# A change to a kernel

A Trainium2 kernel in raw Bass. Each change is traced through the code before it is run; then its result is given, and at the end why.

## The inputs

From the reference program:

~~~python
kernel_name = 'mk_gps_d1_gnn_r32_90b7ad'
~~~

The reference program's inputs, by name, type and shape:

~~~text
x: float32 [3125, 256]
src: int32 [50000]
dst: int32 [50000]
L0_gnn_W1: float32 [256, 512]
L0_gnn_b1: float32 [512]
L0_gnn_g1: float32 [512]
L0_gnn_bt1: float32 [512]
L0_gnn_W2: float32 [512, 256]
L0_gnn_b2: float32 [256]
L0_gnn_g2: float32 [256]
L0_gnn_bt2: float32 [256]
L0_gnn_eps_gin: float32 []
L0_mix_Wq: float32 [4, 256, 256]
L0_mix_Wk: float32 [4, 256, 256]
L0_mix_Wv: float32 [4, 256, 256]
L0_mix_Wo: float32 [4, 256, 256]
L0_mix_bo: float32 [4, 256]
L0_mix_ln1_g: float32 [4, 256]
L0_mix_ln1_b: float32 [4, 256]
L0_mix_W1: float32 [4, 256, 1024]
L0_mix_b1: float32 [4, 1024]
L0_mix_W2: float32 [4, 1024, 256]
L0_mix_b2: float32 [4, 256]
L0_mix_ln2_g: float32 [4, 256]
L0_mix_ln2_b: float32 [4, 256]
L0_ffn_router_w: float32 [8, 256]
L0_ffn_w1: float32 [8, 256, 256]
L0_ffn_b1: float32 [8, 256]
L0_ffn_w2: float32 [8, 256, 256]
L0_ffn_b2: float32 [8, 256]
~~~

## The kernel

This version passes the check below. Parts that the changes do not touch are left out, as marked.

~~~python
from contextlib import ExitStack
import concourse.bass as bass
from concourse import mybir
F32 = mybir.dt.float32
F16 = mybir.dt.float16
I32 = mybir.dt.int32
U32 = mybir.dt.uint32
ALU = mybir.AluOpType
ACT = mybir.ActivationFunctionType
AX = mybir.AxisListType.X
ds = bass.ds
N, D, L, E = 3125, 256, 4, 8
P = 128
TT = 125
TG = 5
GT = TT * TG
NG = N // GT
NT = N // TT
KC = D // P
FF = 4 * D
FC = FF // P
HEADS, DH = 8, 32
SCALE = DH ** -0.25
EPS = 1e-5
EDGES = 50000
ER = EDGES // TT
# ... lines 27 to 32 stand in the diff
GF = 2 * D
GC = GF // P
W_UP = 64.0
K_UP = 256.0
C_DOWN = 1.0 / (W_UP * K_UP)
PARTS = ((0, 375), (375, 250))
PAIRS = ((0, 250), (250, 250), (500, 125))
PASSES = ((0, 0), (0, 1), (1, 0))
QV0, K0, WO0, WA = 0, KC * 2 * D, KC * 3 * D, 2050
W10, W20, WB = 0, KC * FF, 4100
WAS, WBS = WA // NG, WB // NG
NPRM = 6 * KC + FC
MWC = 8195
MWS = MWC // NG
def build(nc, a):
    ctx = ExitStack()
    with ctx:
# ... lines 50 to 53 left out
        X = sb("X", [TT, NT * D], F32)
        Z = sb("Z", [TT, (NT + 1) * D], F32)
        ft32 = sb("FT", [P, KC * N], F32)[:, :]
        FT = ft32.bitcast(F16).rearrange("p (s c n) -> p s c n", s=2, c=KC)
        KV = sb("KV", [P, 12800], F32)
# ... lines 59 to 63 left out
        H1 = sb("H1", [TT, TG, D], F32)
# ... lines 65 to 72 left out
        PR0 = sb("PR0", [P, 2 * KC], F32)
# ... lines 74 to 76 left out
        EXPO = sb("EXPO", [P, 8], F32)
# ... lines 78 to 85 left out
        KSG = sb("KSG", [P, KC, 3], F32)
# ... lines 87 to 98 left out
        DSTI, DSTF = KV[:TT, 0:ER].bitcast(I32), KV[:TT, ER:2 * ER]
        EDGI = hid32[:, 2750:2750 + NT + 1].bitcast(I32)
        EDGF = sb("EDGF", [P, NT + 1], F32)[:, :]
        JUNK = KV[:TT, 2 * ER:2 * ER + NT * ER].rearrange("p (t n) -> p t n", t=NT)
        ONES = hid32[:, 2800:2800 + P]
        CNT = sb("CNT", [TT, NT + 1], F32)
# ... lines 105 to 126 left out
        GPR = sb("GPR", [P, 3 * GC + 3 * KC], F32)
# ... lines 128 to 133 left out
        BVE = sb("BVE", [P, 4, GC], F32)
# ... lines 135 to 141 left out
        LG = Z[:, 0:NT * E].rearrange("p (t e) -> p t e", e=E)
        RT = Z[:, NT * E:9 * NT * E].rearrange("p (k t e) -> p k t e", k=8, e=E)
        RM = Z[:, 2000:2000 + 6 * NT].rearrange("p (k t) -> p k t", k=6)
        R8 = sb("R8", [TT, E], F32)
        R8I = sb("R8I", [TT, E], I32)
        CB = Z[:, 9 * NT * E:10 * NT * E].rearrange("p (t e) -> p t e", e=E)
# ... lines 148 to 152 left out
        PT = ctx.enter_context(nc.psum_tensor("PT", [P, 2, 512], F32))
        TM = ctx.enter_context(nc.psum_tensor("TM", [P, 2, 512], F32))
        KTP = [b.rearrange("p b c -> p (b c)")[:TT, :TG * P].rearrange("p (j c) -> p j c", j=TG)
               for b in (FFP[:, 0:2, :], FFP[:, 2:4, :])]
        class Unit:
            def __init__(self, k):
                self.ST = sb(f"ST{k}", [TT, TG, 6], F32)
                self.MV = sb(f"MV{k}", [TT, TG, 2], F32)
                self.VE = sb(f"VE{k}", [TT, TG], F32)
                self.RS = sb(f"RS{k}", [TT, TG], F32)
                self.MR = sb(f"MR{k}", [TT, TG], F32)
                self.stats = sem(f"ln{k}_stats")
                self.moments = sem(f"ln{k}_moments")
                self.scales = sem(f"ln{k}_scales")
                self.h = sem(f"ln{k}_h")
                self.turned = sem(f"ln{k}_turned")
                self.hi = sem(f"ln{k}_hi")
                self.lo = sem(f"ln{k}_lo")
        UX, U1, U2, U3 = Unit("x"), Unit("1"), Unit("2"), Unit("3")
        names = """edge_consts list_step bn_step x_loaded xn_hl_hi xn_hl_lo xn_stored z_init ctx_scl fac ctx_turned k_sum consts consts0 prm0_loaded prm_loaded wa_loaded wa_used wa_split wb_loaded wb_used wb_split k_mm k_max v_hi q_max qv_mm qv_evac q_exp q_sum q_rinv q_norm q_turned q_hi q_lo ke ke_turned kt_hi kt_lo ctx_zero ctx_mm ctx_acc ctx_lo m_mm m_hi m_lo ao_mm ao_evac f1_mm g_hi g_lo f2_mm f2_evac eps_ready out_stored xhl_free held dst_loaded cnt cnt_mm g_list list_ready consts1 bias_step oh_loc oh_done agg_mm agg_add gw_loaded zs z_turned zt t_mm t_evac t_stat bn_mv bn_b xhl_loaded xhl_used th_relu th_hi th_lo y_mm y_evac y_stat r_relu r_turned x1 x_in_loaded x_in_used x_plus mw_loaded mw_used mw_split rw_lo x_tok log_mm log rt comb cbg cb_turned ct cb_mm cb_add e1_mm eg_hi eg_lo e2_mm e_out""".split()
        S = {n: sem(n) for n in names}
        idx_loaded = [sem(f"idx_loaded{u}") for u in range(RING)]
        gathered = [sem(f"gathered{u}") for u in range(RING)]
        block = ctx.enter_context(nc.Block())
        def by_twos(engine, body):
            with engine.Fori(0, NG // 2) as i:
                for u in range(2):
                    body(2 * i + u, u, False)
            body(NG - 1, (NG - 1) % 2, True)
        def hold(engine, semaphore, value):
            engine.wait_ge(semaphore, value)
            engine.sem_inc(S["held"], 1)
        def xt(t):
            return X[:, ds(t * D, D)]
        def ft(part, k, off, w):
            return FT[:, part, k, ds(off, w)]
        @block.sync
        def _(sp):
            sp.dma_start(X[:, 0:TG * D].rearrange("p (j d) -> p j d", j=TG),
                         a["x"][0:GT, :].rearrange("(j p) d -> p j d", j=TG)).then_inc(S["x_loaded"], 16)
            sp.dma_start(DSTI, a["dst"]).then_inc(S["dst_loaded"], 16)
            sp.dma_start(PR0[:, :], a["prm0"]).then_inc(S["prm0_loaded"], 16)
            sp.dma_start(EPSB[:, 0:1], a["eps"].broadcast_to([TT, 1])).then_inc(S["prm0_loaded"], 16)
            sp.dma_start(BSF, a["bias"]).then_inc(S["prm0_loaded"], 16)
            sp.sem_inc(S["xhl_free"], 1)
            def load_x(g):
                sp.dma_start(X[:, ds(g * (TG * D), TG * D)].rearrange("p (j d) -> p j d", j=TG),
                             a["x"].rearrange("(g j p) d -> g p j d", g=NG, j=TG)[ds(g, 1)]
                             .rearrange("a p j d -> p (a j) d")).then_inc(S["x_loaded"], 16)
            def load_wa0(g):
                sp.wait_ge(S["wa_used"], g + 1)
                sp.dma_start(STA[:, :], a["wa"][0, :, ds(g, 1), :].rearrange("p a c -> p (a c)"))\
                    .then_inc(S["wa_loaded"], 16)
            def store_xn(g):
                sp.wait_ge(S["xn_hl_lo"], g + 1)
                sp.dma_start(a["xn_hl"].rearrange("(g j p) d -> g p j d", g=NG, j=TG)[ds(g, 1)]
                             .rearrange("a p j d -> p (a j) d"), XHL).then_inc(S["xn_stored"], 16)
                sp.wait_ge(S["xn_stored"], 16 * g + 16)
                sp.sem_inc(S["xhl_free"], 1)
            load_wa0(0)
            with sp.Fori(0, NG - 1) as g:
                sp.wait_ge(S["x_loaded"], 16 * g + 16)
                load_x(g + 1)
            with sp.Fori(0, NG - 1) as g:
# ... lines 217 to 228 left out
            with sp.Fori(0, L) as l:
# ... lines 230 to 232 left out
                def load_wb(l, g):
                    sp.wait_ge(S["wb_used"], l * NG + g + 1)
                    sp.dma_start(STB[:, :], a["wb"][ds(l, 1), :, ds(g, 1), :].rearrange("b p a c -> p (b a c)"))\
                        .then_inc(S["wb_loaded"], 16)
                load_wb(l, 0)
                edges_of(l * NG, range(EXTRA, RING))
                with sp.Fori(1, NG) as g:
                    load_wb(l, g)
                def next_wa(l, g):
                    sp.wait_ge(S["wa_used"], l * NG + g + NG + 1)
                    sp.dma_start(STA[:, :], a["wa"][ds(l + 1, 1), :, ds(g, 1), :].rearrange("b p a c -> p (b a c)"))\
                        .then_inc(S["wa_loaded"], 16)
                with sp.Fori(0, NG - 1) as g:
# ... lines 246 to 249 left out
            sp.wait_ge(S["f2_evac"], L * NG * TG + 1)
            sp.dma_start(GW1, a["gw1"]).then_inc(S["gw_loaded"], 16)
            sp.dma_start(GPR[:, :], a["gprm"]).then_inc(S["gw_loaded"], 16)
            sp.dma_start(RWF[:, 0, :], a["rw"]).then_inc(S["gw_loaded"], 16)
            sp.dma_start(EB1[:, :], a["eb1"]).then_inc(S["gw_loaded"], 16)
            sp.dma_start(EB2, a["eb2"]).then_inc(S["gw_loaded"], 16)
            with sp.Fori(0, NG) as g:
                sp.wait_ge(S["x_in_used"], g + 1)
                sp.dma_start(XIN[:, :, :], a["x"].rearrange("(g j p) d -> g p j d", g=NG, j=TG)[ds(g, 1)]
                             .rearrange("a p j d -> p (a j) d")).then_inc(S["x_in_loaded"], 16)
            sp.wait_ge(S["x_plus"], NG)
            def load_xn(g, u):
                sp.wait_ge(S["xhl_used"], g + 1)
                sp.wait_ge(S["xhl_loaded"], 16 * g + 16)
                sp.dma_start(XHL2[u], a["xn_hl"].rearrange("(g j p) d -> g p j d", g=NG, j=TG)[ds(g, 1)]
                             .rearrange("a p j d -> p (a j) d")).then_inc(S["xhl_loaded"], 16)
            sp.sem_inc(S["xhl_loaded"], 16)
            by_twos(sp, lambda g, u, last: load_xn(g, u))
            with sp.Fori(0, NG) as g:
                sp.wait_ge(S["mw_used"], g + 1)
                sp.dma_start(STM, a["mw"][:, ds(g, 1), :].rearrange("p a c -> p (a c)")).then_inc(S["mw_loaded"], 16)
            with sp.Fori(0, NG) as g:
                sp.wait_ge(S["e_out"], g * (E * TG) + E * TG + 1)
                sp.dma_start(a["out"].rearrange("(g j p) d -> g p j d", g=NG, j=TG)[ds(g, 1)].rearrange("a p j d -> p (a j) d"),
                             X[:, ds(g * (TG * D), TG * D)].rearrange("p (j d) -> p j d", j=TG))\
                    .then_inc(S["out_stored"], 16)
            sp.wait_ge(S["out_stored"], 16 * NG)
        @block.gpsimd
        def _(pool):
            pool.sem_inc(S["wa_used"], 1)
# ... lines 280 to 285 stand in the diff
            pool.memset(SELF, W_UP).then_inc(S["consts0"], 1)
            pool.iota(KIDI[:, :], pattern=[[P, 2]], base=0, channel_multiplier=1).then_inc(S["consts0"], 1)
            pool.iota(IOTI, pattern=[[1, TT]], base=0, channel_multiplier=0).then_inc(S["consts0"], 1)
            pool.iota(R8I[:, :], pattern=[[-1, E]], base=E, channel_multiplier=0).then_inc(S["consts0"], 1)
            pool.iota(EDGI, pattern=[[TT, NT + 1]], base=0, channel_multiplier=0).then_inc(S["consts0"], 1)
            pool.wait_ge(S["consts0"], 8)
# ... lines 292 to 304 stand in the diff
            pool.affine_select(out=SELF, in_=SELF, compare_op=ALU.is_ge, fill=0.0, base=1,
                               pattern=[[2, L], [0, TT]], channel_multiplier=-1).then_inc(S["consts1"], 1)
            hold(pool, S["consts1"], 1)
            pool.tensor_copy(SEL[:, :, :], SELF).then_inc(S["consts"], 1)
            pool.affine_select(out=heads, in_=heads, compare_op=ALU.is_ge, fill=0.0, base=DH - 1,
                               pattern=[[DH, P // DH], [0, DH]], channel_multiplier=-1).then_inc(S["consts"], 1)
            pool.tensor_copy(KIDX[:, 0, :], KIDI[:, :]).then_inc(S["consts"], 1)
            pool.tensor_copy(IOTA[:, :], IOTI).then_inc(S["consts"], 1)
            pool.tensor_copy(R8[:, :], R8I[:, :]).then_inc(S["consts"], 1)
            pool.memset(Z[:, NT * D:(NT + 1) * D], 0.0).then_inc(S["consts"], 1)
            pool.memset(ONES, 1.0).then_inc(S["consts"], 1)
# ... lines 316 to 328 stand in the diff
                pool.wait_ge(S["wa_split"], 3 * i + 2)
                pool.tensor_tensor(WAs[:, 1, ds(g * WAS, WAS)], STA[:, :], WAs[:, 0, ds(g * WAS, WAS)],
                                   ALU.subtract).then_inc(S["wa_split"], 1)
                hold(pool, S["wa_split"], 3 * i + 3)
                pool.sem_inc(S["wa_used"], 1)
            def split_b(i, g):
                hold(pool, S["wb_split"], 3 * i + 1)
                pool.tensor_scalar(STB[:, :], STB[:, :], W_UP, 0.0, ALU.mult, ALU.add).then_inc(S["wb_split"], 1)
                pool.wait_ge(S["wb_split"], 3 * i + 2)
                pool.tensor_tensor(WBs[:, 1, ds(g * WBS, WBS)], STB[:, :], WBs[:, 0, ds(g * WBS, WBS)],
# ... lines 339 to 345 stand in the diff
                split_a(g, g)
            rstd(U1, NG - 1)
            split_a(NG - 1, NG - 1)
            def gathers(n, slots):
                for r in slots:
                    pool.wait_ge(idx_loaded[r], 16 * n + 16)
                    hold(pool, S["agg_mm"], n * RING + r + 1)
                    for c in range(EC):
                        pool.indirect_dma_start(
                            out=GAT[:, r, c, :], out_offset=None, in_=a["xn_hl"],
                            in_offset=bass.IndirectOffsetOnAxis(ap=IDXR[:, r, 2 * c:2 * c + 1].bitcast(U32), axis=0))\
                            .then_inc(gathered[r], 16)
            hold(pool, S["xn_stored"], 16 * NG)
            gathers(0, range(EXTRA))
            with pool.Fori(0, L) as l:
                def phase_a(g):
                    n = l * NG + g
                    pool.wait_ge(S["q_turned"], n * 3 + 1)
                    for j in range(TG):
                        pool.wait_ge(S["q_rinv"], 2 * n + (1 if j < 3 else 2))
                        pool.tensor_tensor(QN[:, j, :].rearrange("p (h c) -> p h c", h=HEADS),
                                           QS[:, j, :].rearrange("p (h c) -> p h c", h=HEADS),
                                           RINV[:, j, :].unsqueeze(2).to_broadcast([TT, HEADS, DH]), ALU.mult)\
                            .then_inc(S["q_norm"], 1)
                    split_b(n, g)
                phase_a(0)
                with pool.Fori(1, NG) as g:
                    phase_a(g)
                gathers(l * NG, range(EXTRA, 4))
                rstd(U2, l * NG)
                gathers(l * NG, range(4, RING))
                with pool.Fori(0, NG - 1) as g:
                    n = l * NG + g
                    gathers(n + 1, range(0, 4))
                    rstd(U2, n + 1)
                    gathers(n + 1, range(4, RING))
                    rstd(U1, n + NG)
# ... lines 383 to 385 left out
                rstd(U1, l * NG + 2 * NG - 1)
            def bn_scales(i, chunks, g0, b0):
                pool.wait_ge(S["bn_mv"], (GC, GC + KC)[i])
                pool.tensor_scalar(BVE[:, 0, :chunks], BMV[:, :chunks, 1], 1.0, EPS, ALU.mult, ALU.add).then_inc(S["bn_step"], 1)
                pool.wait_ge(S["bn_step"], 4 * i + 1)
                pool.tensor_tensor(BVE[:, 1, :chunks], BVE[:, 0, :chunks], EXPO[:, :chunks], ALU.pow).then_inc(S["bn_step"], 1)
                pool.wait_ge(S["bn_step"], 4 * i + 2)
                pool.tensor_tensor(BVE[:, 2, :chunks], BVE[:, 1, :chunks], GPR[:, g0:g0 + chunks], ALU.mult).then_inc(S["bn_step"], 1)
                pool.wait_ge(S["bn_step"], 4 * i + 3)
                pool.tensor_tensor(BVE[:, 0, :chunks], BVE[:, 2, :chunks], BMV[:, :chunks, 0], ALU.mult).then_inc(S["bn_step"], 1)
                pool.wait_ge(S["bn_step"], 4 * i + 4)
                pool.tensor_tensor(BVE[:, 3, :chunks], GPR[:, b0:b0 + chunks], BVE[:, 0, :chunks], ALU.subtract).then_inc(S["bn_b"], 1)
            pool.wait_ge(S["gw_loaded"], 80)
            pool.tensor_scalar(RWF[:, 1, :], RWF[:, 0, :], W_UP, 0.0, ALU.mult, ALU.add).then_inc(S["rw_lo"], 1)
            pool.wait_ge(S["rw_lo"], 1)
            pool.tensor_copy(RW[:, 0, :], RWF[:, 1, :]).then_inc(S["rw_lo"], 1)
            pool.wait_ge(S["rw_lo"], 2)
            pool.tensor_tensor(RW[:, 1, :], RWF[:, 1, :], RW[:, 0, :], ALU.subtract).then_inc(S["rw_lo"], 1)
            hold(pool, U1.h, (L + 1) * NT)
            pool.sem_inc(S["x_in_used"], 1)
            with pool.Fori(0, NG) as g:
                xg = X[:, ds(g * TG * D, TG * D)].rearrange("p (j d) -> p j d", j=TG)
                pool.wait_ge(S["x_in_loaded"], 16 * g + 16)
                pool.tensor_tensor(xg, xg, XIN[:, :, :], ALU.add).then_inc(S["x_plus"], 1)
                hold(pool, S["x_plus"], g + 1)
                pool.sem_inc(S["x_in_used"], 1)
            bn_scales(0, GC, GC, 2 * GC)
            bn_scales(1, KC, 3 * GC + KC, 3 * GC + 2 * KC)
            def add_tokens(g):
                xg = X[:, ds(g * TG * D, TG * D)].rearrange("p (j d) -> p j d", j=TG)
                pool.wait_ge(U3.h, (g + 1) * TG)
                pool.tensor_tensor(xg, xg, H1[:, :, :], ALU.add).then_inc(S["x_tok"], 1)
            rstd(U3, 0)
            with pool.Fori(1, NG) as g:
                add_tokens(g - 1)
                rstd(U3, g)
            add_tokens(NG - 1)
        @block.tensor
        def _(pe):
            pe.sem_inc(S["q_turned"], 1)
            pe.sem_inc(S["ke_turned"], 2)
            pe.sem_inc(S["ctx_mm"], 2)
            for c in ("y_mm", "cb_mm"):
                pe.sem_inc(S[c], 1)
            pe.sem_inc(S["r_turned"], 1)
            pe.sem_inc(S["z_turned"], 1)
            pe.sem_inc(S["agg_mm"], RING)
            for U in (U1, U2, U3):
                pe.sem_inc(U.turned, 1)
            def turn(U, u, H, free, pairs=(0, 1, 2)):
                for i in pairs:
                    off, w = PAIRS[i]
                    pe.wait_ge(U.h, u * TG + (2 * i + 2 if i < 2 else TG))
                    if i in free:
                        pe.wait_ge(*free[i])
                    for t in range(w // TT):
                        for c in range(KC):
                            last = pe.transpose(PT[:, i % 2, c * 250 + t * TT:c * 250 + (t + 1) * TT],
                                                H[:, 2 * i + t, c * P:(c + 1) * P], IDF[:TT, :TT])
                    last.then_inc(U.turned, 1)
            def mm3(out, lhs, rhs, chunks, more=False):
                for k in range(chunks):
                    for s, (x, y) in enumerate(PASSES):
                        last = pe.matmul(out, lhs(x, k), rhs(y, k), start=(k == 0 and s == 0),
                                         stop=(not more and k == chunks - 1 and s == len(PASSES) - 1))
                return last
            pe.wait_ge(S["consts"], 10)
# ... lines 453 to 462 stand in the diff
                                 start=False, stop=True)
            def k_product(l, g, n):
                pe.wait_ge(U1.lo, 3 * n + 4)
                pe.wait_ge(S["kt_lo"], KC * n + KC)
                for m in range(KC):
                    for p, (off, w) in enumerate(PARTS):
                        mm3(FFP[:, 2 * m + p, :w],
                            lambda x, k: WAs[:, x, K0 + k * D + m * P:K0 + k * D + (m + 1) * P],
                            lambda y, k: ft(y, k, g * GT + off, w), KC).then_inc(S["k_mm"], 1)
            def qv_product(l, g, n, tiles=range(TG)):
                for j in tiles:
                    if j != 1:
                        pe.wait_ge(S["qv_evac"], n * TG + 1 + (j - 1 if j else 0))
                    mm3(TM[:TT, j % 2, :], lambda x, k: ft(x, k, g * GT + j * TT, TT),
                        lambda y, k: WAs[:, y, QV0 + k * 2 * D:QV0 + (k + 1) * 2 * D], KC).then_inc(S["qv_mm"], 1)
            def turn_q(n, pairs=(0, 1, 2)):
                for i in pairs:
                    off, w = PAIRS[i]
                    pe.wait_ge(S["q_norm"], n * TG + (2 * i + 2 if i < 2 else TG) + 1)
                    if i != 1:
                        pe.wait_ge(S["q_lo"], n * 3 + 1 + (1 if i else 0))
# ... lines 484 to 487 left out
                    last.then_inc(S["q_turned"], 1)
            def attention_out(l, g, n, first, second):
                for j in range(TG):
                    if j == 0:
                        pe.wait_ge(*first)
                        pe.wait_ge(S["q_lo"], 3 * n + 4)
                    if j == 1:
                        pe.wait_ge(*second)
                    if j > 1:
                        pe.wait_ge(S["ao_evac"], n * TG + j)
                    mm3(TM[:TT, j % 2, :D], lambda x, k: ft(x, k, g * GT + j * TT, TT),
                        lambda y, k: M[:, y, k, :], KC, more=True)
                    bias(TM[:TT, j % 2, :D], l, 0).then_inc(S["ao_mm"], 1)
            def aggregate(n, u, free):
                pe.wait_ge(S["oh_done"], n * RING + u + 1)
# ... lines 503 to 635 left out
            def gnn2(g, u, last_group):
                for m in range(KC):
                    for p, (off, w) in enumerate(PARTS):
# ... lines 639 to 647 left out
                        tiles = range(off // TT, (off + w) // TT)
# ... lines 649 to 726 left out
            def expert_group(g, last):
# ... lines 728 to 735 left out
                with pe.Fori(1, E // 2 - 1) as h:
# ... lines 737 to 742 left out
            pe.wait_ge(S["mw_used"], NG + 1)
            pe.wait_ge(S["log"], NG + 1)
# ... lines 745 to 747 left out
            with pe.Fori(0, NG - 1) as g:
# ... lines 749 to 751 left out
        def _(act):
            def split_hi(stage, loaded, W, w, split, i, g):
                act.wait_ge(loaded, 16 * i + 16)
                act.activation(W[:, 0, ds(g * w, w)], stage[:, :], ACT.Copy, scale=W_UP).then_inc(split, 1)
            def split_hi_a(i, g):
                split_hi(STA, S["wa_loaded"], WAs, WAS, S["wa_split"], i, g)
            def ln_hi(U, u, g, scale, bias, pairs=(0, 1, 2)):
                for i in pairs:
                    off, w = PAIRS[i]
                    act.wait_ge(U.turned, 3 * u + i + 2)
                    for c in range(KC):
                        ps = PT[:, i % 2, c * 250:c * 250 + w]
                        act.activation(ft(0, c, g * GT + off, w), ps, ACT.Identity,
                                       bias=bias[:, c:c + 1], scale=scale[:, c:c + 1]).then_inc(U.hi, 1)
                        act.activation(ps, ps, ACT.Identity,
                                       bias=bias[:, c:c + 1], scale=scale[:, c:c + 1]).then_inc(U.hi, 1)
            act.wait_ge(S["prm0_loaded"], 48)
            act.activation(EPSB[:, 1:2], EPSB[:, 0:1], ACT.Identity, bias=1.0, scale=1.0).then_inc(S["eps_ready"], 1)
            act.wait_ge(S["eps_ready"], 1)
            def rows_of_xn(g):
                for j in range(TG):
                    act.wait_ge(UX.h, g * TG + j + 1)
                    if j == 0:
                        act.wait_ge(S["xhl_free"], g + 1)
                    act.activation(XHL[:, j, 0:D], xt(g * TG + j), ACT.Copy).then_inc(S["xn_hl_hi"], 1)
                    act.activation(Z[:, ds(g * (TG * D) + j * D, D)], xt(g * TG + j), ACT.Copy,
                                   scale=EPSB[:, 1:2]).then_inc(S["z_init"], 1)
# ... lines 779 to 788 stand in the diff
            def q_hi(g, n, pairs=(0, 1, 2)):
                for i in pairs:
                    off, w = PAIRS[i]
                    act.wait_ge(S["q_turned"], 3 * n + i + 2)
                    act.activation(FT[:, 0, :, ds(g * GT + off, w)],
                                   PT[:, i % 2, 0:500].rearrange("p (c w) -> p c w", c=KC)[:, :, :w],
                                   ACT.Copy, scale=W_UP).then_inc(S["q_hi"], 1)
            def phase_a(l, g, n, with_q):
                act.wait_ge(S["k_max"], 8 * n + 7)
                act.activation(FAC[:, :], KDIF[:, :], ACT.Exp, scale=SCALE / W_UP).then_inc(S["fac"], 1)
                def v_hi(j):
                    act.wait_ge(S["qv_mm"], n * TG + j + 1)
                    act.activation(V[:, 0, j * D:(j + 1) * D], TM[:TT, j % 2, D:2 * D], ACT.Copy).then_inc(S["v_hi"], 1)
                for m in range(KC):
                    for p, (off, w) in enumerate(PARTS):
                        if p == 0:
                            if m == 1:
                                v_hi(0)
                                if with_q:
                                    q_hi(g - 1, n - 1, (0, 1))
                            act.wait_ge(S["ke_turned"], KC * n + m + 1)
                        act.activation(KE[:, m, off:off + w], FFP[:, 2 * m + p, :w], ACT.Exp, bias=NKB[:, m:m + 1],
                                       scale=SCALE / W_UP, accum_out=KSG[:, m, p:p + 1]).then_inc(S["ke"], 1)
                def q_exp(j):
                    act.wait_ge(S["qv_evac"], n * TG + j + 2)
                    act.activation(QS[:, j, :], QS[:, j, :], ACT.Exp, scale=SCALE / W_UP).then_inc(S["q_exp"], 1)
                def kt_hi(m):
                    act.wait_ge(S["ke_turned"], KC * n + m + 3)
                    act.wait_ge(S["ctx_mm"], KC * n + m + 1)
                    act.activation(KT[:, 0, m, :, :], KTP[m], ACT.Copy, scale=K_UP).then_inc(S["kt_hi"], 1)
                def early(pairs):
                    if with_q:
                        q_hi(g - 1, n - 1, pairs)
                    else:
                        ln_hi(U1, n + NG - 1, NG - 1, PRM[:, 16:18], PRM[:, 18:20], pairs)
                if not with_q:
                    act.wait_ge(S["prm_loaded"], 16 * l + 16)
                v_hi(1)
                if not with_q:
                    early((0, 1))
                q_exp(0)
# ... lines 830 to 844 left out
            def gelu(n):
                for m in range(FC):
                    for p, (off, w) in enumerate(PARTS):
                        ps = FFP[:, 2 * (m % 2) + p, :w]
                        act.wait_ge(S["f1_mm"], 16 * n + 2 * m + p + 1)
                        act.activation(HID[:, 0, m, off:off + w], ps, ACT.Gelu, bias=PRM[:, 8 + m:9 + m],
                                       scale=1 / W_UP).then_inc(S["g_hi"], 1)
                        act.activation(ps, ps, ACT.Gelu, bias=PRM[:, 8 + m:9 + m],
                                       scale=1 / W_UP).then_inc(S["g_hi"], 1)
# ... lines 854 to 877 left out
            act.sem_inc(S["zt"], 1)
            act.sem_inc(S["t_evac"], 4)
            act.sem_inc(S["y_evac"], 4)
            act.sem_inc(S["ct"], 1)
# ... lines 882 to 888 left out
            def gnn1(g, u, last):
                for m in range(GC):
                    for p, (off, w) in enumerate(PARTS):
                        act.wait_ge(S["t_mm"], 8 * g + 2 * m + p + 1)
                        act.activation(TH[:, m, ds(g * GT + off, w)], FFP[:, 2 * (m % 2) + p, :w], ACT.Identity,
                                       bias=GPR[:, m:m + 1]).then_inc(S["t_evac"], 1)
                    if m == 1 and not last:
                        zt_copy(g + 1, 1 - u)
            def relu_hi(g, u):
                for m in range(GC):
                    act.activation(HID[:, 0, GC * u + m, :], TH[:, m, ds(g * GT, GT)], ACT.Relu,
                                   bias=BVE[:, 3, m:m + 1], scale=BVE[:, 2, m:m + 1]).then_inc(S["th_hi"], 1)
                    act.activation(TH[:, m, ds(g * GT, GT)], TH[:, m, ds(g * GT, GT)], ACT.Relu,
                                   bias=BVE[:, 3, m:m + 1], scale=BVE[:, 2, m:m + 1]).then_inc(S["th_relu"], 1)
            def gnn2(g, u, last):
                if not last:
                    relu_hi(g + 1, 1 - u)
                for m in range(KC):
                    for p, (off, w) in enumerate(PARTS):
                        hold(act, S["y_mm"], 4 * g + 2 * m + p + 2)
                        act.activation(Y[:, m, ds(g * GT + off, w)], FFP[:, 2 * m + p, :w], ACT.Identity,
                                       bias=GPR[:, 3 * GC + m:3 * GC + m + 1], scale=1 / W_UP).then_inc(S["y_evac"], 1)
# ... lines 911 to 917 left out
            def relu_out(g, u):
                for c in range(KC):
                    act.activation(ZT[:, u, c, :], Y[:, c, ds(g * GT, GT)], ACT.Relu, bias=BVE[:, 3, c:c + 1],
                                   scale=BVE[:, 2, c:c + 1]).then_inc(S["r_relu"], 1)
# ... lines 922 to 949 left out
            def expert_gelu(g, e, q):
                x = g * E + e
                for m in range(KC):
                    for p, (off, w) in enumerate(PARTS):
                        ps = FFP[:, 2 * m + p, :w]
                        hold(act, S["e1_mm"], 4 * x + 2 * m + p + 1)
                        act.activation(HID[:, 0, 2 * q + m, off:off + w], ps, ACT.Gelu,
                                       bias=EB1[:, ds(e * KC + m, 1)], scale=1 / W_UP).then_inc(S["eg_hi"], 1)
                        act.activation(ps, ps, ACT.Gelu, bias=EB1[:, ds(e * KC + m, 1)],
                                       scale=1 / W_UP).then_inc(S["eg_hi"], 1)
# ... lines 960 to 974 left out
        def _(v):
# ... lines 976 to 978 left out
            v.sem_inc(U1.lo, 1)
            v.sem_inc(U2.lo, 1)
            v.sem_inc(U3.lo, 1)
            v.sem_inc(S["oh_loc"], RING)
            v.sem_inc(S["agg_add"], 1)
            v.sem_inc(S["k_sum"], 1)
            for c in ("x1", "log", "cb_add", "e_out", "mw_used"):
                v.sem_inc(S[c], 1)
            v.sem_inc(S["eg_lo"], 4)
            def stats(U, u, src):
                for j in range(TG):
                    v.bn_stats(U.ST[:, j, :], src(j)).then_inc(U.stats, 1)
                hold(v, U.stats, u * TG + TG)
                for j in range(TG):
                    v.bn_aggr(U.MV[:, j, :], U.ST[:, j, :]).then_inc(U.moments, 1)
            def norm(U, u, src, dst):
                v.wait_ge(U.scales, 3 * u + 3)
                for j in range(TG):
                    v.tensor_scalar(dst(j), src(j), U.RS[:, j:j + 1], U.MR[:, j:j + 1], ALU.mult,
                                    ALU.subtract).then_inc(U.h, 1)
            def ln_lo(U, u, g, pairs=(0, 1, 2)):
                for i in pairs:
                    off, w = PAIRS[i]
                    v.wait_ge(U.hi, 12 * u + 4 * (i + 1))
                    v.tensor_tensor(FT[:, 1, :, ds(g * GT + off, w)],
                                    PT[:, i % 2, 0:500].rearrange("p (c w) -> p c w", c=KC)[:, :, :w],
                                    FT[:, 0, :, ds(g * GT + off, w)], ALU.subtract).then_inc(U.lo, 1)
            tile_of = lambda g: lambda j: X[:, ds(g * (TG * D) + j * D, D)]
            def first_norms(g, before, after):
                norm(UX, g, tile_of(g), tile_of(g))
                if after:
                    hold(v, S["x_loaded"], 16 * g + 32)
                    stats(UX, g + 1, tile_of(g + 1))
                if before:
                    v.wait_ge(U1.turned, 3 * (g - 1) + 1)
                    norm(U1, g - 1, tile_of(g - 1), lambda j: H1[:, j, :])
                hold(v, UX.h, (g + 1) * TG)
                stats(U1, g, tile_of(g))
                for j in range(TG):
                    v.wait_ge(S["xn_hl_hi"], g * TG + j + 1)
                    last = v.tensor_tensor(XHL[:, j, D:2 * D], tile_of(g)(j), XHL[:, j, 0:D], ALU.subtract)
                last.then_inc(S["xn_hl_lo"], 1)
                if before:
# ... lines 1022 to 1029 stand in the diff
            v.tensor_copy(SEG[:, :], SEGI[:, :]).then_inc(S["list_step"], 1)
            v.wait_ge(S["list_step"], 2)
            v.tensor_tensor(GRF[:, 0, 0:NT], SEG[:, 1:NT + 1], SEG[:, 0:NT], ALU.subtract).then_inc(S["list_step"], 1)
            v.wait_ge(S["list_step"], 3)
            v.tensor_scalar(GRI[:, :], GRF[:, 0, 0:NT], 1 / EG, (EG - 1) / (2 * EG), ALU.mult, ALU.add).then_inc(S["list_step"], 1)
            v.wait_ge(S["list_step"], 4)
            v.tensor_copy(GRF[:, 1, 0:NT], GRI[:, :]).then_inc(S["list_step"], 1)
            v.memset(GRF[:, 4, :], 1.0).then_inc(S["list_step"], 1)
            v.memset(GRF[:, 3, 0:1], 0.0).then_inc(S["list_step"], 1)
            v.wait_ge(S["list_step"], 7)
            v.tensor_tensor_scan(GRF[:, 2, 0:NT], GRF[:, 4, 0:NT], GRF[:, 1, 0:NT], 0.0, ALU.mult, ALU.add)\
                .then_inc(S["list_step"], 1)
            v.wait_ge(S["list_step"], 8)
            v.scalar_tensor_tensor(GRF[:, 3, 1:NT + 1], GRF[:, 2, 0:NT], -float(EG), SEG[:, 1:NT + 1], ALU.mult, ALU.add)\
                .then_inc(S["list_step"], 1)
            v.wait_ge(S["list_step"], 9)
            v.tensor_tensor(GRF[:, 0, 0:NT], GRF[:, 3, 1:NT + 1], GRF[:, 3, 0:NT], ALU.subtract).then_inc(S["list_step"], 1)
            v.wait_ge(S["consts"], 10)
            v.tensor_scalar(KIDX[:, 1, :], KIDX[:, 0, :], float(EG), None, ALU.mult).then_inc(S["list_step"], 1)
            v.wait_ge(S["list_step"], 10)
            for h in range(2):
                v.tensor_scalar(GMK[:, h, 0, :], GRF[:, 2, 0:NT], KIDX[:, 0, h:h + 1], None, ALU.is_le).then_inc(S["list_step"], 1)
                v.wait_ge(S["list_step"], 11 + 2 * h + 1)
                v.tensor_tensor(GMK[:, h, 1, :], GMK[:, h, 0, :], GRF[:, 0, 0:NT], ALU.mult).then_inc(S["list_step"], 1)
            v.wait_ge(S["list_step"], 15)
            for h in range(2):
                v.tensor_reduce(LSF[:, h, 1:2], GMK[:, h, 0, :], AX, ALU.add).then_inc(S["list_step"], 1)
                v.tensor_reduce(LSF[:, h, 0:1], GMK[:, h, 1, :], AX, ALU.add).then_inc(S["list_step"], 1)
            v.wait_ge(S["list_step"], 19)
            v.tensor_tensor(KIDX[:, 0, :], LSF[:, :, 0], KIDX[:, 1, :], ALU.add).then_inc(S["list_step"], 1)
            v.wait_ge(S["list_step"], 20)
            v.tensor_scalar(LSF[:, :, 0], KIDX[:, 0, :], float(EDGES), None, ALU.min).then_inc(S["g_list"], 1)
            v.wait_ge(S["cnt"], NT - 1)
            v.wait_ge(S["g_list"], 1)
            for w in range(2):
                for h in range(2):
                    v.tensor_scalar(DIAG[:, w, h, :], IDF[:, :], LSF[:, h, w:w + 1], None, ALU.mult).then_inc(S["g_list"], 1)
            v.wait_ge(S["prm0_loaded"], 48)
            v.tensor_scalar(BSF[:, 0:D], BSF[:, 0:D], W_UP, None, ALU.mult).then_inc(S["bias_step"], 1)
            v.tensor_reduce(EVEN[:, 0:1], IDF[:2 * L, 0:2 * L].rearrange("p (l w) -> p w l", w=2)[:, 0, :], AX, ALU.add).then_inc(S["bias_step"], 1)
            v.tensor_reduce(EVEN[:, 1:2], IDF[:2 * L, 0:2 * L].rearrange("p (l w) -> p w l", w=2)[:, 1, :], AX, ALU.add).then_inc(S["bias_step"], 1)
            v.wait_ge(S["bias_step"], 3)
            v.tensor_copy(BSH, BSF).then_inc(S["bias_step"], 1)
            v.wait_ge(S["bias_step"], 4)
            v.tensor_tensor(BSR, BSF, BSH, ALU.subtract).then_inc(S["bias_step"], 1)
            v.wait_ge(S["bias_step"], 5)
            v.tensor_scalar(BSR, BSR, EVEN[:, 1:2], None, ALU.mult).then_inc(S["bias_step"], 1)
            v.wait_ge(S["bias_step"], 6)
            v.scalar_tensor_tensor(BIAS[:, :], BSH, EVEN[:, 0:1], BSR, ALU.mult, ALU.add).then_inc(S["g_list"], 1)
            v.wait_ge(S["cnt_mm"], 2)
            v.tensor_copy(LROW[0:1, :], TM[0:1, 1, :]).then_inc(S["list_ready"], 1)
# ... lines 1081 to 1087 stand in the diff
            norm(U1, NG - 1, tile_of(NG - 1), lambda j: H1[:, j, :])
            hold(v, S["z_init"], NT)
            def one_hot(n, u):
                hold(v, idx_loaded[u], 16 * n + 16)
                v.tensor_scalar(LOC[:, u, :], IDXR[:, u, :].rearrange("p (c w) -> p w c", w=2)[:, 1, :],
                                TBF[:, ds(n * RING + u, 1)], None, ALU.subtract).then_inc(S["oh_loc"], 1)
                v.wait_ge(S["agg_mm"], n * RING + u + 1)
                v.wait_ge(S["oh_loc"], (n + 1) * RING + u + 1)
                for c in range(EC):
                    last = v.tensor_scalar(OH[:, u, c, :], IOTA[:, :], LOC[:, u, c:c + 1], None, ALU.is_equal)
                last.then_inc(S["oh_done"], 1)
            def sums(n, u):
                tile = v.value_load(LROW[0:1, ds(256 + (n * RING + u), 1)], min_val=0, max_val=NT)
                z = Z[:, ds(tile * D, D)]
                v.wait_ge(S["agg_mm"], (n + 1) * RING + u + 1)
                v.wait_ge(S["agg_add"], n * RING + u + 1)
                v.tensor_tensor(z, TM[:TT, u % 2, :D], z, ALU.add).then_inc(S["agg_add"], 1)
            def q_lo(g, n, pairs=(0, 1, 2)):
                for i in pairs:
                    off, w = PAIRS[i]
                    v.wait_ge(S["q_hi"], 3 * n + i + 1)
                    v.scalar_tensor_tensor(FT[:, 1, :, ds(g * GT + off, w)],
                                           PT[:, i % 2, 0:500].rearrange("p (c w) -> p c w", c=KC)[:, :, :w], W_UP,
                                           FT[:, 0, :, ds(g * GT + off, w)], ALU.mult, ALU.subtract)\
                        .then_inc(S["q_lo"], 1)
            def kt_lo(n, m):
                v.wait_ge(S["kt_hi"], KC * n + m + 1)
                v.scalar_tensor_tensor(KT[:, 1, m, :, :], KTP[m], K_UP, KT[:, 0, m, :, :], ALU.mult, ALU.subtract)\
                    .then_inc(S["kt_lo"], 1)
            def ctx_add(n):
                for m in range(KC):
                    v.wait_ge(S["ctx_mm"], KC * n + m + 3)
                    v.wait_ge(S["ctx_scl"], KC * n + m + 1)
                    v.tensor_tensor(CTXA[:, m, :], PT[:, m, :P], CTXA[:, m, :], ALU.add).then_inc(S["ctx_acc"], 1)
            def phase_a(l, g, n, with_q):
                for m in range(KC):
                    for p, (off, w) in enumerate(PARTS):
                        v.wait_ge(S["k_mm"], 4 * n + 2 * m + p + 1)
                        v.tensor_reduce(KMX[:, m, p:p + 1], FFP[:, 2 * m + p, :w], AX, ALU.max).then_inc(S["k_max"], 1)
                v.wait_ge(S["ctx_zero"], 3 * l + 3)
                v.wait_ge(S["k_max"], 8 * n + 4)
                v.tensor_reduce(KM[:, :], KMX[:, :, :], AX, ALU.max).then_inc(S["k_max"], 1)
                v.wait_ge(S["k_max"], 8 * n + 5)
                v.tensor_tensor(KDIF[:, :], KMX[:, :, 2], KM[:, :], ALU.subtract).then_inc(S["k_max"], 1)
                v.tensor_scalar(NKB[:, :], KM[:, :], -SCALE / W_UP, None, ALU.mult).then_inc(S["k_max"], 1)
                v.wait_ge(S["k_max"], 8 * n + 6)
                v.tensor_copy(KMX[:, :, 2], KM[:, :]).then_inc(S["k_max"], 1)
# ... lines 1135 to 1139 left out
                    v.tensor_scalar(CTXA[:, m, :], CTXA[:, m, :], FAC[:, m:m + 1], None, ALU.mult).then_inc(S["ctx_scl"], 1)
                v.wait_ge(S["k_sum"], 2 * n + 1)
                v.tensor_tensor(KSG[:, :, 2], KS[:, :], FAC[:, :], ALU.mult).then_inc(S["k_sum"], 1)
# ... lines 1143 to 1147 left out
                    v.tensor_reduce(QMX[:, j, :], q, AX, ALU.max).then_inc(S["q_max"], 1)
# ... lines 1149 to 1154 left out
                def q_sum(i):
# ... lines 1156 to 1184 left out
                v.tensor_reduce(KS[:, :], KSG[:, :, :], AX, ALU.add).then_inc(S["k_sum"], 1)
# ... lines 1186 to 1195 left out
            def moments(U, u):
# ... lines 1197 to 1209 left out
                st2 = lambda j: tile_stats(U2, n + 1, g + 1, S["ao_evac"], n + 1, j)
                out = lambda j: residual(n, g, S["f2_mm"], F_S, S["f2_evac"], j)
                st1 = lambda j: tile_stats(U1, n + NG, g, S["f2_evac"], n, j)
# ... lines 1213 to 1279 left out
                v.scalar_tensor_tensor(CTX[:, 0, :, :], ctx_t, C_DOWN, heads, ALU.mult, ALU.mult).then_inc(S["ctx_lo"], 1)
                v.scalar_tensor_tensor(CTXM[:, :, :], ctx_t, C_DOWN, heads, ALU.mult, ALU.mult).then_inc(S["ctx_lo"], 1)
                v.wait_ge(S["ctx_lo"], 3 * l + 2)
                v.tensor_tensor(CTX[:, 1, :, :], CTXM[:, :, :], CTX[:, 0, :, :], ALU.subtract).then_inc(S["ctx_lo"], 1)
# ... lines 1284 to 1292 left out
                        tile_stats(U2, n0, 0, S["ao_evac"], n0, j - 1)
# ... lines 1294 to 1309 left out
                v.tensor_copy(H1[:, :, :], Z[:, ds(g * (TG * D), TG * D)].rearrange("p (j d) -> p j d", j=TG)).then_inc(S["zs"], 1)
# ... lines 1311 to 1317 left out
            def th_lo(g, u):
# ... lines 1319 to 1330 left out
                v.sem_inc(S["xhl_used"], 1)
# ... lines 1332 to 1340 left out
            v.sem_inc(S["xhl_used"], 2)
# ... lines 1342 to 1351 left out
                    v.tensor_tensor(x, TM[:TT, j % 2, :D], x, ALU.add).then_inc(S["x1"], 1)
# ... lines 1353 to 1398 left out
            v.tensor_reduce(RM[:, 0, :], LG[:, :, :], AX, ALU.max).then_inc(S["rt"], 1)
            v.wait_ge(S["rt"], 1)
            v.tensor_tensor(wide(0), LG[:, :, :], per(0), ALU.subtract).then_inc(S["rt"], 1)
            v.wait_ge(S["rt"], 3)
            v.tensor_reduce(RM[:, 1, :], wide(1), AX, ALU.add).then_inc(S["rt"], 1)
# ... lines 1404 to 1406 left out
            v.tensor_tensor(wide(2), wide(1), per(2), ALU.mult).then_inc(S["rt"], 1)
# ... lines 1408 to 1411 left out
                v.tensor_reduce(RM[:, 3 + k, :], wide(src), AX, ALU.max).then_inc(S["rt"], 1)
                v.wait_ge(S["rt"], n + 1)
                v.tensor_tensor(wide(3), wide(src), per(3 + k), ALU.is_equal).then_inc(S["rt"], 1)
                v.wait_ge(S["rt"], n + 2)
                v.tensor_tensor(wide(4), wide(3), r8, ALU.mult).then_inc(S["rt"], 1)
                v.wait_ge(S["rt"], n + 3)
                v.tensor_reduce(RM[:, 5, :], wide(4), AX, ALU.max).then_inc(S["rt"], 1)
                v.wait_ge(S["rt"], n + 4)
                v.tensor_tensor(wide(5 + k), wide(4), per(5), ALU.is_equal).then_inc(S["rt"], 1)
# ... lines 1421 to 1423 left out
                    v.scalar_tensor_tensor(wide(7), wide(5), -2.0, wide(2), ALU.mult, ALU.add).then_inc(S["rt"], 1)
# ... lines 1425 to 1427 left out
            v.tensor_tensor(RM[:, 0, :], RM[:, 3, :], RM[:, 4, :], ALU.add).then_inc(S["rt"], 1)
            v.tensor_tensor(wide(0), wide(5), wide(6), ALU.add).then_inc(S["rt"], 1)
            v.wait_ge(S["rt"], n + 2)
            v.tensor_scalar(RM[:, 1, :], RM[:, 0, :], 1e-12, None, ALU.max).then_inc(S["rt"], 1)
            v.tensor_tensor(wide(1), wide(0), wide(2), ALU.mult).then_inc(S["rt"], 1)
# ... lines 1433 to 1435 left out
            v.tensor_tensor(wide(3), wide(1), per(2), ALU.mult).then_inc(S["rt"], 1)
            v.wait_ge(S["rt"], n + 6)
            v.tensor_scalar(CB[:, :, :], wide(3), 1 / W_UP, None, ALU.mult).then_inc(S["comb"], 1)
# ... lines 1439 to 1441 left out
                v.tensor_copy(CBG, RT[:, 3, ds(g * TG, TG), :].rearrange("p t e -> p (t e)")).then_inc(S["cbg"], 1)
# ... lines 1443 to 1455 left out
            def expert_step(g, e, following, q):
                lo = lambda m, p: expert_lo(*following, q, m, p) if following else None
# ... lines 1458 to 1472 left out
                    v.tensor_tensor(x, TM[:TT, j % 2, :D], x, ALU.add).then_inc(S["cb_add"], 1)
# ... lines 1474 to 1545 left out
~~~

## The check

Each version is built for the chip and then run in the instruction-level simulator with its race detector on. The run must end, and the outputs must be finite and agree with the reference within bounds. A version can fail by a data race, a semaphore race, a deadlock, NaN or inf, wrong values, a read of memory that it has not written, or a refusal by the build. The simulator fills memory that was never written with NaN and refuses most reads of bytes that still belong to an earlier tile.

## Change 1, to the kernel above

~~~diff
--- before.py
+++ after.py
@@ -27,6 +27,7 @@
 EC = 4
 EG = EC * P
 UNITS = EDGES // EG + NT
+NA = 14
 RING = 6
 EXTRA = UNITS - L * NG * RING
 assert 0 < EXTRA <= 2
@@ -280,6 +281,13 @@
             pool.sem_inc(S["wb_used"], 1)
             pool.sem_inc(S["q_norm"], 1)
             pool.sem_inc(S["x_tok"], 1)
+            def rstd(U, u):
+                hold(pool, U.moments, (u + 1) * TG)
+                pool.tensor_scalar(U.VE[:, :], U.MV[:, :, 1], 1.0, EPS, ALU.mult, ALU.add).then_inc(U.scales, 1)
+                pool.wait_ge(U.scales, 3 * u + 1)
+                pool.tensor_tensor(U.RS[:, :], U.VE[:, :], EXPO[:TT, 0:TG], ALU.pow).then_inc(U.scales, 1)
+                pool.wait_ge(U.scales, 3 * u + 2)
+                pool.tensor_tensor(U.MR[:, :], U.MV[:, :, 0], U.RS[:, :], ALU.mult).then_inc(U.scales, 1)
             pool.memset(EXPO[:, :], -0.5).then_inc(S["consts0"], 1)
             pool.memset(IDF[:, :], 0.0).then_inc(S["consts0"], 1)
             pool.memset(MASK[:, :], 1.0).then_inc(S["consts0"], 1)
@@ -292,13 +300,12 @@
             pool.tensor_copy(EDGF, EDGI).then_inc(S["edge_consts"], 1)
             pool.wait_ge(S["edge_consts"], 1)
             pool.tensor_scalar(EDGF, EDGF, 1.0, -0.5, ALU.mult, ALU.add).then_inc(S["edge_consts"], 1)
-            hold(pool, S["dst_loaded"], 16)
-            pool.tensor_copy(DSTF, DSTI).then_inc(S["edge_consts"], 1)
             pool.affine_select(out=IDF[:, :], in_=IDF[:, :], compare_op=ALU.not_equal, fill=1.0, base=0,
                                pattern=[[-1, P]], channel_multiplier=1).then_inc(S["consts0"], 1)
             heads = MASK[:, :].rearrange("p (b c) -> p b c", c=DH)
             pool.affine_select(out=heads, in_=heads, compare_op=ALU.is_ge, fill=0.0, base=0,
                                pattern=[[-DH, P // DH], [0, DH]], channel_multiplier=1).then_inc(S["consts0"], 1)
+            rstd(UX, 0)
             pool.affine_select(out=SELF, in_=SELF, compare_op=ALU.is_ge, fill=0.0, base=0,
                                pattern=[[-2, L], [0, TT]], channel_multiplier=1).then_inc(S["consts0"], 1)
             pool.wait_ge(S["consts0"], 11)
@@ -316,13 +323,6 @@
             pool.memset(CNT[:, 0:1], -float(ER)).then_inc(S["consts"], 1)
             pool.memset(CNT[:, NT:NT + 1], float(ER)).then_inc(S["consts"], 1)
             pool.tensor_scalar(ID64[:, :], IDF[:TT, :TT], W_UP, 0.0, ALU.mult, ALU.add).then_inc(S["consts"], 1)
-            def rstd(U, u):
-                hold(pool, U.moments, (u + 1) * TG)
-                pool.tensor_scalar(U.VE[:, :], U.MV[:, :, 1], 1.0, EPS, ALU.mult, ALU.add).then_inc(U.scales, 1)
-                pool.wait_ge(U.scales, 3 * u + 1)
-                pool.tensor_tensor(U.RS[:, :], U.VE[:, :], EXPO[:TT, 0:TG], ALU.pow).then_inc(U.scales, 1)
-                pool.wait_ge(U.scales, 3 * u + 2)
-                pool.tensor_tensor(U.MR[:, :], U.MV[:, :, 0], U.RS[:, :], ALU.mult).then_inc(U.scales, 1)
             def split_a(i, g):
                 hold(pool, S["wa_split"], 3 * i + 1)
                 pool.tensor_scalar(STA[:, :], STA[:, :], W_UP, 0.0, ALU.mult, ALU.add).then_inc(S["wa_split"], 1)
@@ -339,7 +339,6 @@
                                    ALU.subtract).then_inc(S["wb_split"], 1)
                 hold(pool, S["wb_split"], 3 * i + 3)
                 pool.sem_inc(S["wb_used"], 1)
-            rstd(UX, 0)
             with pool.Fori(0, NG - 1) as g:
                 rstd(UX, g + 1)
                 rstd(U1, g)
@@ -453,10 +452,11 @@
             turn(U1, 0, H1, {2: (U1.lo, 2)})
             pe.wait_ge(S["cnt"], NT - 1)
             pe.matmul(TM[:, 0, 0:NT + 1], ONES[:TT], CNT[:, :], start=True, stop=True).then_inc(S["cnt_mm"], 1)
+            turn(U1, 1, H1, {0: (U1.lo, 4), 2: (U1.lo, 5)})
             pe.wait_ge(S["g_list"], 6)
             pe.matmul(TM[:, 1, :], ONES, DIAG.rearrange("p w h n -> p (w h n)"), start=True, stop=True).then_inc(S["cnt_mm"], 1)
             pe.wait_ge(S["list_ready"], 3)
-            with pe.Fori(1, NG - 1) as g:
+            with pe.Fori(2, NG - 1) as g:
                 turn(U1, g, H1, {0: (U1.lo, g * 3 + 1), 2: (U1.lo, g * 3 + 2)})
             def bias(out, l, w):
                 return pe.matmul(out, SEL[:, ds(l, 1), :].rearrange("p a c -> p (a c)"), BIAS[:, w * D:(w + 1) * D],
@@ -779,10 +779,16 @@
             rows_of_xn(0)
             split_hi_a(0, 0)
             act.wait_ge(S["edge_consts"], 3)
-            for t in range(1, NT):
-                act.activation(JUNK[:, t, :], DSTF, ACT.Sign, bias=EDGF[:TT, t:t + 1], scale=-1.0,
-                               accum_out=CNT[:, t:t + 1]).then_inc(S["cnt"], 1)
-            with act.Fori(1, NG) as g:
+            def count_edges(tiles):
+                for t in tiles:
+                    act.activation(JUNK[:, t, :], DSTF, ACT.Sign, bias=EDGF[:TT, t:t + 1], scale=-1.0,
+                                   accum_out=CNT[:, t:t + 1]).then_inc(S["cnt"], 1)
+            count_edges(range(1, NA))
+            rows_of_xn(1)
+            split_hi_a(1, 1)
+            ln_hi(U1, 0, 0, PR0[:, 0:KC], PR0[:, KC:2 * KC])
+            count_edges(range(NA, NT))
+            with act.Fori(2, NG) as g:
                 rows_of_xn(g)
                 split_hi_a(g, g)
                 ln_hi(U1, g - 1, g - 1, PR0[:, 0:KC], PR0[:, KC:2 * KC])
@@ -1022,8 +1028,11 @@
                     ln_lo(U1, g - 1, g - 1)
             hold(v, S["x_loaded"], 16)
             stats(UX, 0, tile_of(0))
+            v.wait_ge(S["dst_loaded"], 16)
+            v.tensor_copy(DSTF, DSTI).then_inc(S["edge_consts"], 1)
             first_norms(0, False, True)
-            first_norms(1, True, True)
+            with v.Fori(1, 3) as g:
+                first_norms(g, True, True)
             v.wait_ge(S["cnt_mm"], 1)
             v.tensor_scalar(SEGI[:, :], TM[:, 0, 0:NT + 1], 0.5, EDGES / 2, ALU.mult, ALU.add).then_inc(S["list_step"], 1)
             v.wait_ge(S["list_step"], 1)
@@ -1081,7 +1090,7 @@
             v.tensor_scalar(TBF[:, :], TM[:, 1, 256:512], float(TT), None, ALU.mult).then_inc(S["list_ready"], 1)
             hold(v, S["list_ready"], 2)
             v.sem_inc(S["list_ready"], 1)
-            with v.Fori(2, NG - 1) as g:
+            with v.Fori(3, NG - 1) as g:
                 first_norms(g, True, True)
             first_norms(NG - 1, True, False)
             v.wait_ge(U1.turned, 3 * (NG - 1) + 1)
~~~

### Trace

1. The hunks in order.
   - Constants: `NA = 14` is added.
   - Pool: `def rstd` moves up, ahead of the first memsets.
   - Pool: `hold(pool, S["dst_loaded"], 16)` and `pool.tensor_copy(DSTF, DSTI)...edge_consts` are removed, and `rstd(UX, 0)` now sits between the affine_selects.
   - Pool: the old `rstd` definition and the old call are removed.
   - PE: `turn(U1, 1, ...)` is hoisted between the two `cnt_mm` matmuls, and the loop starts at 2. PT banks and U1.lo are touched.
   - ACT: the counting is split at NA, with group 1's `rows_of_xn`, `split_hi_a` and `ln_hi(U1, 0, 0)` between the halves. The loop starts at 2.
   - Vector: the DSTF copy arrives with `.then_inc(S["edge_consts"], 1)`. Groups 1 and 2 run before the list work, and the later loop starts at 3.

2. `rstd` placement. It reads EXPO, whose memset increments `consts0`, and the pool passes `pool.wait_ge(S["consts0"], 8)` before the call. UX.moments comes from `stats(UX, 0, tile_of(0))`, which needs only `x_loaded`. The `consts0` total is unchanged: the increments that `rstd` makes go to `U.scales` and `held`. Closed.

3. Counts on ACT. NT = 25. `range(1, 14)` gives 13 and `range(14, 25)` gives 11, so the total is 24 = NT-1, the value that PE and the vector engine wait for. Each t writes its own JUNK row and CNT column. Closed.

4. Can the split counting deadlock?
   - Between the halves ACT needs UX.h 6..10, from the norm of `first_norms(1)`, which follows UX scales for group 1. It also needs `xhl_free` 2, which is the initial 1 plus the store of group 0. That store needs `xn_hl_lo` 1 from `first_norms(0)`.
   - `split_hi_a(1, 1)` needs `wa_loaded` 32. SP issues that load after `wa_used` 2, which the pool raises in `split_a(0, 0)`. That follows `rstd(UX, 1)` and `rstd(U1, 0)`, both fed by early vector stats.
   - `ln_hi(U1, 0, 0)` needs turned 2, 3, 4. PE's `turn(U1, 0)` runs before its `cnt` wait. Its third pair needs U1.lo 2 = initial 1 + the first `ln_lo` of group 0, which runs in `first_norms(1)` after `xn_hl_hi` 10. ACT has issued those rows by then. No cycle.

5. Group 2 ahead of the list.
   - `first_norms(2)` waits for turned 4, which `turn(U1, 0)` delivers, then writes H1 for group 1.
   - PE's hoisted `turn(U1, 1)` first waits for `cnt` 24, which no longer depends on the vector engine beyond `first_norms(1)`. It then needs U1.h 7, 9, 10 and lo 4, 5. Lo 4 is 1 + 3 from group 0, and lo 5 is the first pair of group 1.
   - ACT's loop trip g=2 does `rows_of_xn(2)` and then `ln_hi(U1, 1, 1)`, giving hi 16, 20, 24 for `ln_lo(U1, 1, 1)`. Only after that does the vector engine reach `cnt_mm` 1, which is already issued.
   - PE's next trip, g=2, has waits lo 7 and 8. Group 1 gives lo 7, and the first pair of group 2 gives lo 8. The vector loop from 3 to 23 and the tail continue the same numbering. Closed.

6. PT reuse at the hoisted turn. Bank 0 is guarded by lo 4 (group 0 fully read) for pair 0 and by lo 5 for pair 2. Bank 1's last reader is lo 3, covered by the same lo 4 wait that precedes it in PE's order. TM bank 0 is read by the SEGI line after `cnt_mm` 1, and TM is not touched by the turn. Closed.

7. The moved DSTF copy. DSTI lands in KV and the vector engine waits for `dst_loaded` 16, so the read is ordered. The destination is fp32 from int32 in SBUF, which the vector engine may do: the Trainium skill's page on VectorE says integers are converted, exact below 2^24. ACT's reader waits for `edge_consts` 3, and exactly three increments exist: the EDGF copy, the EDGF scale and the DSTF copy. The data that ACT reads is complete at 3. Closed for ACT.

8. The other wait on `edge_consts`. The pool has
   `pool.tensor_copy(EDGF, EDGI).then_inc(S["edge_consts"], 1)`,
   `pool.wait_ge(S["edge_consts"], 1)`,
   `pool.tensor_scalar(EDGF, EDGF, 1.0, -0.5, ...)`.
   Formerly the DSTF copy came third on the pool, after this wait, so value 1 could only mean that the EDGF copy was complete. Now the vector engine adds 1 on its own. Does anything order the vector increment after the pool's wait? Its printed path is `x_loaded` 16, UX stats with a hold on U.stats, the bn_aggr instructions and `dst_loaded` 16. None of these comes from the pool. The few lines left out at the head of the vector block, 976 to 978, are unseen, but the printed sequence holds no pool wait.
   So the value 1 can come from the pool's copy or from the vector engine's copy.

9. Consequence. On a schedule where the vector copy finishes first, the pool passes with the EDGF copy possibly unfinished, and the in-place `tensor_scalar` on EDGF loses its ordering with the copy. The Trainium skill's GPSIMD page says that completion gates what waits on the semaphore and does not hold back the next Pool instruction. Each core works on its own partitions here, so wrong data is not certain. The wait is nevertheless ambiguous on every schedule, since the two increments are unordered with respect to it.

10. Do other semaphores mix engines the same way? `wa_split` is raised by ACT and the pool, but alternately: ACT's 3i+1 is awaited by the pool, and ACT's next is gated by `wa_loaded`, behind `wa_used`. `held` is raised by every engine, but no printed line waits on it. The new mix on `edge_consts` has no such chain.

11. Weighing. Deadlock, counts and PSUM reuse close. The fault is the wait at `edge_consts` 1, which an unrelated vector increment can meet. It belongs to the wait itself rather than to a lucky timing, and any data race on EDGF would follow from it. The forecast is a semaphore race.

Verdict before the run: it fails with a semaphore race (chance of passing: 6 in 100).

### Result

The version failed with a semaphore race.

~~~text
SemaphoreRace: DVE (I-7413) increments semaphore 128:edge_consts from 2 to 3 and is not ordered after Pool (I-625)'s wait for it >= 1, which can be met by Pool (I-623) (incremented it to 1) and also by this update: on hardware the wait may pass after either.
~~~

## Trying a fix

Step 8 found this: DVE (I-7413) is the DSTF copy's increment, Pool (I-625) the wait for at least 1, Pool (I-623) the EDGF copy. A repair must order the DVE increment after that wait; Pool's second increment already follows it, and ACT's count stays 3.

~~~diff
--- before.py
+++ after.py
@@ -1030,4 +1030,5 @@
             stats(UX, 0, tile_of(0))
             v.wait_ge(S["dst_loaded"], 16)
+            v.wait_ge(S["edge_consts"], 2)
             v.tensor_copy(DSTF, DSTI).then_inc(S["edge_consts"], 1)
             first_norms(0, False, True)
~~~

The value 2 needs both Pool increments, and the second comes from an instruction behind Pool's wait for 1, so the DVE increment can no longer meet that wait. Pool reaches 2 ahead of `rstd(UX, 0)`, with no printed wait on the vector engine before it, so no cycle appears. The total stays 3 and no semaphore is added. The remaining risk is an overlap between left-out buffers that the reordered groups expose and the first fault hid. Chance of passing: 86 in 100.

The patched version passed the check.

The run confirms that ordering the vector increment behind Pool's wait removes the race and shows no second fault; it does not cover a chip, where the patched version was not run. The try's "must" is too strict: the increment may also be ordered after the one that the wait counts, so by the rule a vector wait for 1 would do. The patch cures the fault but adds order that the data do not need: the `DSTF` copy gives up its overlap with Pool's edge constants. The norms behind it wait for Pool's later `rstd(UX, 0)` anyway. The rest of the change stands.

## Why change 1 failed

The message names an update that could meet a wait and is not ordered after it. Such an update is safe when it is ordered after the wait or after the increments that the wait counts; this one was ordered after neither. Before the change Pool's program order did that, since the `DSTF` copy followed the wait.

Harm on a chip is unclear (not run). An early pass would leave the in-place EDGF `tensor_scalar` without semaphore order after its copy. The printed operands suggest the same core on the same partitions, but `hid32`'s definition is left out.

The trace in hindsight. The trace's forecast was right. Step 8 decided it, asking who else can raise `edge_consts` to 1.

Step 5 is false in "The vector loop from 3 to 23": NG = 3125 / 625 = 5, so `v.Fori(3, NG - 1)` runs the single trip g=3, and the tail is group 4. The numbering argument survives. Its "no longer depends" is false too: before the change the counting needed nothing of the vector engine beyond `first_norms(0)`, so the change adds the need for `first_norms(1)`.

Step 10 goes beyond the print in "raised by every engine": the printed `hold` calls are on Pool, ACT and the vector engine, and parts of the other two blocks are left out. It also names two semaphores, not all the mixed ones.

Step 8 left lines 976 to 978 open; the message settles that the increment was not ordered after the wait. Step 9's possible data race on EDGF was not reported. It rests on an early pass of the wait, which the patched version rules out, although both engines still raise the semaphore.

To carry over. When a producer moves to another engine but keeps its semaphore, check every lower-valued wait on that semaphore, not just the final total: an intermediate wait that does not count the moved increment but could be met by it is sound only if that increment is ordered after the wait or after the increments that the wait counts.
